# A change to a kernel

A Trainium2 kernel in Tile. Each change is traced through the code before it is run; then its result is given, and at the end why.

## The inputs

The reference program's inputs, by name, type and shape:

~~~text
x: float32 [2, 512, 64, 32]
L0_conv_Wq: float32 [576, 512]
L0_conv_Wk: float32 [576, 512]
L0_conv_Wv: float32 [512, 512]
L0_conv_Wout: float32 [512, 512]
L0_conv_bout: float32 [512]
L1_attn_Wqkv: float32 [512, 1536]
L1_attn_Wout: float32 [512, 512]
L1_attn_bout: float32 [512]
L1_attn_conv_w: float32 [8, 1, 33, 1]
L1_ffn_qidx: int32 [512, 512]
L1_ffn_scales: float32 [4096]
L1_ffn_W: float32 [512, 512]
~~~

## The kernel

This version passes the check below. Parts that the changes do not touch are left out, as marked.

~~~python
from contextlib import ExitStack
import numpy as np
import concourse.bass as bass
import concourse.tile as tile
from concourse import bass_isa, mybir
from concourse._compat import with_exitstack
from concourse.masks import make_identity
F32 = mybir.dt.float32
I32 = mybir.dt.int32
AF = mybir.ActivationFunctionType
ALU = mybir.AluOpType
AX = mybir.AxisListType
P = 128
B, C, H, W = 2, 512, 64, 32
S = H * W
KC = C // P
HEADS, D = 8, 64
NPAIR = HEADS // 2
TB = 512
NTB = S // TB
NST = S // P
LM, POOL = 256, S // 256
PINV_ITERS = 6
KER, HALO = 33, 16
BANDW = P + 2 * HALO + 2 * (P - HALO)
# ... lines 26 to 49 left out
    done=None,
):
    nc = tc.nc
    dram = ctx.enter_context(tc.tile_pool(name="dram", bufs=1, space=bass.MemoryType.DRAM))
    const = ctx.enter_context(tc.tile_pool(name="const", bufs=1))
    small = ctx.enter_context(tc.tile_pool(name="small", bufs=4))
    ps = ctx.enter_context(tc.tile_pool(name="ps", bufs=2, space=bass.MemoryType.PSUM))
    if done is None:
        x1_d = dram.tile([B, C, S], F32, name="x1_d")
        xh_d = dram.tile([B, C, S], F32, name="xh_d")
    else:
        x1_d, xh_d, pooled, pooled_ctx = done
    band_d = dram.tile([HEADS, P * (BANDW + 1)], F32, name="band_d")
    ident = const.tile([P, P], F32, name="ident")
    make_identity(nc, ident)
    mean_w = const.tile([P, P], F32, name="mean_w")
    nc.vector.memset(mean_w, 1.0 / C)
    eps = const.tile([P, 1], F32, name="eps")
    nc.vector.memset(eps, 1e-5)
    b0_sb = const.tile([P, KC], F32, name="b0_sb")
    nc.sync.dma_start(b0_sb, b0)
    b1_sb = const.tile([P, KC], F32, name="b1_sb")
    nc.sync.dma_start(b1_sb, b1)
    def chunked(ap):
        return ap.rearrange("(k p) n -> p k n", p=P)
    def sc_bank(name):
        return ps.tile([P, 512], F32, tag="sc", name=name, bufs=4)
    def pt_bank(name):
        return ps.tile([P, 512], F32, tag="pt", name=name, bufs=2)
    def ms_bank(name):
        return ps.tile([P, 512], F32, tag="ms", name=name, bufs=2)
    def evacuate(i, dst, src):
        if i % 2 == 0:
            nc.vector.tensor_copy(dst, src)
        else:
            nc.scalar.copy(dst, src)
    def weights_of(pool, q_ap, k_ap, n, name):
        p = pool.tile([P, n], F32, tag="p", name=f"p_{name}")
        nch = n // 512
        mx = small.tile([P, nch], F32, tag="mx", name=f"mx_{name}")
# ... lines 90 to 95 left out
        nm = small.tile([P, 1], F32, tag="nm", name=f"nm_{name}")
# ... lines 97 to 100 left out
    def values_of(pool, p, n, v_of, o_ap, name):
        nch = n // P
        pT = pool.tile([P, nch, P], F32, tag="pT", name=f"pT_{name}")
# ... lines 104 to 109 left out
        av = ms_bank(f"av_{name}")
        for c in range(nch):
            nc.tensor.matmul(av[:, : D + 1], lhsT=pT[:, c, :], rhs=v_of(c), start=c == 0, stop=c == nch - 1)
        rs = small.tile([P, 1], F32, tag="rs", name=f"rs_{name}")
        nc.vector.reciprocal(rs, av[:, D : D + 1])
        nc.vector.tensor_scalar(o_ap, av[:, :D], rs, None, ALU.mult)
    def into_columns(o, dst, name):
        ot = ms_bank(f"ot_{name}")
        nc.tensor.transpose(ot[:, :P], o, ident)
        nc.scalar.copy(dst, ot[:, :P])
    def layer_norm(pool, xb, name):
# ... lines 121 to 123 left out
        xn = pool.tile([P, KC, TB], F32, tag="xn", name=f"xn_{name}", bufs=2)
# ... lines 125 to 127 left out
        for k in range(KC):
            sq = pool.tile([P, TB], F32, tag="sq", name=f"sq_{name}_{k}", bufs=2)
            nc.scalar.activation(sq, xn[:, k, :], AF.Square)
            nc.tensor.matmul(var, lhsT=mean_w, rhs=sq, start=k == 0, stop=k == KC - 1)
        rstd = pool.tile([P, TB], F32, tag="rstd", name=f"rstd_{name}", bufs=2)
        nc.scalar.activation(rstd, var, AF.Sqrt, bias=eps, scale=1.0)
# ... lines 134 to 137 left out
    def project(w_of, r_of, nk, dst, scale, i, name):
        pp = sc_bank(f"pp_{name}")
        for k in range(nk):
            nc.tensor.matmul(pp, lhsT=w_of(k), rhs=r_of(k), start=k == 0, stop=k == nk - 1)
        if scale != 1.0:
            nc.scalar.mul(dst, pp, scale)
        else:
            evacuate(i, dst, pp)
    def project_values(pool, x_of, w_of, name):
        v = pool.tile([P, NST, 2, D + 1], F32, tag="v", name=f"v_{name}", bufs=1)
# ... lines 148 to 175 left out
    if done is None:
        pooled_ctx = ExitStack()
        pooled_pool = pooled_ctx.enter_context(tc.tile_pool(name="pooled", bufs=1, side="right"))
        pooled = [pooled_pool.tile([P, KC, LM], F32, name=f"pooled{b}") for b in range(B)]
        with ExitStack() as a_ctx:
            w0 = a_ctx.enter_context(tc.tile_pool(name="w0", bufs=1))
            xpool = a_ctx.enter_context(tc.tile_pool(name="xb0", bufs=5))
            qopool = a_ctx.enter_context(tc.tile_pool(name="qo0", bufs=NPAIR))
            kvpool = a_ctx.enter_context(tc.tile_pool(name="kv0", bufs=1))
            ppool = a_ctx.enter_context(tc.tile_pool(name="p0", bufs=2))
            lnpool = a_ctx.enter_context(tc.tile_pool(name="ln0", bufs=2))
            def load_x(b):
                tiles = []
                for t in range(NTB):
                    xb = xpool.tile([P, KC, TB], F32, tag="xb", name=f"x0_{b}_{t}")
                    nc.sync.dma_start(xb, chunked(x[b])[:, :, t * TB : (t + 1) * TB])
                    tiles.append(xb)
                return tiles
            wq_sb = w0.tile([P, KC + 1, C], F32, name="wq_sb")
            wk_sb = w0.tile([P, KC + 1, C], F32, name="wk_sb")
# ... lines 196 to 199 left out
            emb_sb = w0.tile([P, S], F32, name="emb_sb")
# ... lines 201 to 203 left out
            wv_sb = w0.tile([P, KC, C], F32, name="wv_sb")
            nc.sync.dma_start(wv_sb, chunked(wv0))
            wo0_sb = w0.tile([P, NPAIR, C], F32, name="wo0_sb")
            nc.sync.dma_start(wo0_sb, chunked(wo0))
            for b in range(B):
                if b:
                    xbs = load_x(b)
                qos = []
                for hp in range(NPAIR):
                    cols = slice(hp * P, (hp + 1) * P)
                    qo = qopool.tile([P, S], F32, tag="qo", name=f"qo0_{b}_{hp}")
                    kT = kvpool.tile([P, S], F32, tag="kT", name=f"kT0_{b}_{hp}")
                    qos.append(qo)
                    for t in range(NTB):
                        toks = slice(t * TB, (t + 1) * TB)
                        for w_sb, dst, scale, kind in ((wq_sb, qo, D**-0.5, "q"), (wk_sb, kT, 1.0, "k")):
                            project(
                                lambda k: w_sb[:, k, cols],
                                lambda k: xbs[t][:, k, :] if k < KC else emb_sb[:, toks],
                                KC + 1, dst[:, toks], scale, 0, f"{kind}0_{b}_{hp}_{t}",
                            )
                    v = project_values(
                        kvpool, lambda t: xbs[t], lambda k: wv_sb[:, k, cols], f"0_{b}_{hp}"
                    )
                    def second(i, p, o):
                        qt, h = divmod(i, 2)
                        name = f"0_{b}_{hp}_{qt}_{h}"
                        values_of(ppool, p, S, lambda c: v[:, c, h, :], o[:, h * D : (h + 1) * D], name)
                        if h == 1:
                            into_columns(o, qo[:, qt * P : (qt + 1) * P], name)
                    pending, o = None, None
                    for i in range(2 * NST):
                        qt, h = divmod(i, 2)
                        rows = slice(h * D, (h + 1) * D)
                        if h == 0:
                            o = small.tile([P, P], F32, tag="o", name=f"o0_{b}_{hp}_{qt}", bufs=3)
                        p = weights_of(
                            ppool, qo[rows, qt * P : (qt + 1) * P], kT[rows, :], S, f"0_{b}_{hp}_{qt}_{h}"
                        )
                        if pending is not None:
                            second(*pending)
                        pending = (i, p, o)
                    second(*pending)
                for t in range(NTB):
                    toks = slice(t * TB, (t + 1) * TB)
                    xb = xbs[t]
                    residual_projection(wo0_sb, b0_sb, qos, t, xb, f"0_{b}_{t}")
# ... lines 251 to 253 left out
                    nc.vector.tensor_reduce(
                        pooled[b][:, :, t * (TB // POOL) : (t + 1) * (TB // POOL)],
                        xn.rearrange("p k (m l) -> p k m l", l=POOL),
                        AX.X,
                        ALU.add,
                    )
    keep = ctx.enter_context(tc.tile_pool(name="keep", bufs=1))
    qL = [[keep.tile([P, LM], F32, name=f"qL{b}_{hp}") for hp in range(NPAIR)] for b in range(B)]
    kL = [[keep.tile([P, LM], F32, name=f"kL{b}_{hp}") for hp in range(NPAIR)] for b in range(B)]
    zT_all = keep.tile([P, B * HEADS, 2, LM], F32, name="zT_all")
    band = keep.tile([P, HEADS, BANDW], F32, name="band")
    mT = keep.tile([P, KC, C], F32, name="mT")
    def load_qkv(pool, hp, n, name):
        w = pool.tile([P, KC, n, P], F32, tag="wqkv", name=f"w1_{name}", bufs=2)
        for j in range(n):
            lo = j * HEADS * D + hp * P
            nc.sync.dma_start(w[:, :, j, :], chunked(wqkv[:, lo : lo + P]))
        return w
    with ExitStack() as b_ctx:
        with tc.tile_pool(name="bandrow", bufs=1) as brow:
            rows = brow.tile([P, HEADS, BANDW + 1], F32, name="rows")
            nc.vector.memset(rows, 0.0)
            nc.sync.dma_start(
                rows[:, :, P - HALO : P - HALO + KER], convr.partition_broadcast(P)
            )
            for h in range(HEADS):
                nc.sync.dma_start(band_d[h].rearrange("(p q) -> p q", q=BANDW + 1), rows[:, h, :])
            for h in range(HEADS):
                nc.sync.dma_start(
                    band[:, h, :], band_d[h][: P * BANDW].rearrange("(p q) -> p q", q=BANDW)
                )
        bp = b_ctx.enter_context(tc.tile_pool(name="b1", bufs=1))
        wff_sb = bp.tile([P, KC, C], F32, name="wff_sb")
        nc.sync.dma_start(wff_sb, chunked(wffT))
        sc_sb = bp.tile([P, KC, C // 64], F32, name="sc_sb")
        nc.sync.dma_start(sc_sb, scales)
        wl = bp.tile([P, KC, C], F32, name="wl")
        for k in range(KC):
            qi = bp.tile([P, C], I32, tag="qi", name=f"qi{k}", bufs=1)
            nc.sync.dma_start(qi, qidx[k * P : (k + 1) * P, :])
            qf = bp.tile([P, C], F32, tag="qf", name=f"qf{k}", bufs=2)
            nc.vector.tensor_copy(qf, qi)
            hit = bp.tile([P, C], F32, tag="hit", name=f"neg{k}", bufs=2)
            nc.vector.tensor_scalar(hit, qf, 0.0, float(len(NF4)), ALU.is_lt, ALU.mult)
            nc.vector.tensor_tensor(qf, qf, hit, ALU.add)
            nc.vector.tensor_scalar(qf, qf, 0.0, float(len(NF4) - 1), ALU.max, ALU.min)
            nc.vector.tensor_scalar(wl[:, k, :], qf, 0.0, NF4[0], ALU.is_equal, ALU.mult)
            for i, level in enumerate(NF4):
                if i and level:
                    hit = bp.tile([P, C], F32, tag="hit", name=f"hit{k}_{i}", bufs=2)
                    nc.vector.tensor_scalar(hit, qf, float(i), level, ALU.is_equal, ALU.mult)
                    nc.gpsimd.tensor_tensor(wl[:, k, :], wl[:, k, :], hit, ALU.add)
            for j in range(C // 64):
                blk = wl[:, k, j * 64 : (j + 1) * 64]
                nc.vector.tensor_scalar(blk, blk, sc_sb[:, k, j : j + 1], None, ALU.mult)
        eye = {}
        for val in (7.0, 13.0, 15.0):
            e = bp.tile([P, 2, LM], F32, name=f"eye{int(val)}")
            nc.vector.memset(e, 0.0)
            for k in range(2):
                nc.vector.tensor_scalar(e[:, k, k * P : (k + 1) * P], ident, val, None, ALU.mult)
            eye[val] = e
        X = [bp.tile([P, 2, LM], F32, name=f"X{i}") for i in range(B * HEADS)]
        rsum = bp.tile([P, B * HEADS, 2], F32, name="rsum")
        cmax = bp.tile([P, B * HEADS], F32, name="cmax")
        for hp in range(NPAIR):
            w = load_qkv(bp, hp, 2, f"b_{hp}")
            for b in range(B):
# ... lines 322 to 331 left out
                for h in range(2):
                    idx = b * HEADS + 2 * hp + h
                    rows_h = slice(h * D, (h + 1) * D)
                    sc = sc_bank(f"sc2_{idx}").rearrange("p (t n) -> p t n", n=LM)
                    for t in range(2):
                        nc.tensor.matmul(
                            sc[:, t, :],
                            lhsT=qL[b][hp][rows_h, t * P : (t + 1) * P],
                            rhs=kL[b][hp][rows_h, :],
                            start=True, stop=True,
                        )
                    nm = small.tile([P, 2], F32, tag="nm2", name=f"nm2_{idx}")
                    nc.vector.tensor_reduce(nm, sc, AX.X, ALU.max, negate=True)
                    for t in range(2):
                        nc.scalar.activation(
                            X[idx][:, t, :], sc[:, t, :], AF.Exp, bias=nm[:, t : t + 1], scale=1.0
                        )
                    rs = small.tile([P, 2], F32, tag="rs2", name=f"rs2_{idx}")
                    nc.vector.tensor_reduce(rs, X[idx], AX.X, ALU.add)
                    nc.vector.reciprocal(rs, rs)
                    for t in range(2):
                        nc.vector.tensor_scalar(
                            X[idx][:, t, :], X[idx][:, t, :], rs[:, t : t + 1], None, ALU.mult
                        )
                    nc.vector.tensor_reduce(rsum[:, idx, :], X[idx], AX.X, ALU.add)
                    cs = ms_bank(f"cs_{idx}")
                    for t in range(2):
# ... lines 359 to 362 left out
        rm = bp.tile([P, 1], F32, name="rm")
        nc.vector.tensor_reduce(rm, rsum.rearrange("p a b -> p (a b)"), AX.X, ALU.max)
        rall = bp.tile([P, 1], F32, name="rall")
        nc.gpsimd.partition_all_reduce(rall, rm, P, bass_isa.ReduceOp.max)
        zs = bp.tile([P, 1], F32, name="zs")
        nc.vector.tensor_reduce(zs, cmax, AX.X, ALU.max)
        nc.vector.tensor_scalar(zs, zs, float(C), rall, ALU.mult, ALU.mult)
        nc.vector.tensor_scalar(zs, zs, 1e-12, None, ALU.add)
        nc.vector.reciprocal(zs, zs)
        GRP = 4
        def product(lhsT, rhs, name):
            pr = sc_bank(f"pr_{name}").rearrange("p (t n) -> p t n", n=LM)
            for t in range(2):
                for k in range(2):
                    nc.tensor.matmul(
                        pr[:, t, :], lhsT=lhsT[:, k, t * P : (t + 1) * P], rhs=rhs[:, k, :],
                        start=k == 0, stop=k == 1,
                    )
            return pr
        def transposed(src, tag, name):
            tp = pt_bank(f"tp_{name}").rearrange("p (t n) -> p t n", n=LM)
            for r in range(2):
                for c in range(2):
                    nc.tensor.transpose(tp[:, c, r * P : (r + 1) * P], src[:, r, c * P : (c + 1) * P], ident)
            dst = bp.tile([P, 2, LM], F32, tag=tag, name=f"{tag}_{name}", bufs=GRP)
            nc.scalar.copy(dst, tp)
            return dst
        def minus(val, pr, tag, name):
            dst = bp.tile([P, 2, LM], F32, tag="m", name=f"{tag}_{name}", bufs=GRP + 2)
            nc.vector.scalar_tensor_tensor(dst, pr, -1.0, eye[val], ALU.mult, ALU.add)
            return dst
        for g in range(B * HEADS // GRP):
# ... lines 395 to 397 left out
            for n, i in enumerate(ids):
                z.append(bp.tile([P, 2, LM], F32, tag="z", name=f"z_{i}", bufs=GRP))
                nc.vector.tensor_scalar(z[n], xT[n], zs, None, ALU.mult)
                zT.append(bp.tile([P, 2, LM], F32, tag="zT", name=f"zT_{i}", bufs=GRP))
                nc.vector.tensor_scalar(zT[n], X[i], zs, None, ALU.mult)
            for it in range(PINV_ITERS):
                nm_ = [f"{i}_{it}" for i in ids]
                a, m = [], []
                for n in range(GRP):
                    pr = product(xT[n], z[n], f"a{nm_[n]}")
                    a.append(bp.tile([P, 2, LM], F32, tag="a", name=f"a_{nm_[n]}", bufs=GRP))
# ... lines 409 to 413 left out
                if it < PINV_ITERS - 1:
                    for n in range(GRP):
                        pr = product(zT[n], m[n], f"z{nm_[n]}")
                        z[n] = bp.tile([P, 2, LM], F32, tag="z", name=f"z_{nm_[n]}", bufs=GRP)
                        nc.vector.tensor_scalar(z[n], pr, 0.25, None, ALU.mult)
                    zT = [transposed(z[n], "zT", nm_[n]) for n in range(GRP)]
                else:
                    for n, i in enumerate(ids):
                        pr = product(m[n], zT[n], f"z{nm_[n]}")
                        nc.vector.tensor_scalar(zT_all[:, i], pr, 0.25, None, ALU.mult)
        for m in range(KC):
            mp = sc_bank(f"mp_{m}")
# ... lines 426 to 432 left out
    xhpool = ctx.enter_context(tc.tile_pool(name="xh", bufs=NTB))
    qopool = ctx.enter_context(tc.tile_pool(name="qo1", bufs=NPAIR))
    for b in range(B):
        xhs = []
        for t in range(NTB):
            xh = xhpool.tile([P, KC, TB], F32, tag="xh", name=f"xh_{b}_{t}")
            nc.sync.dma_start(xh, chunked(xh_d[b])[:, :, t * TB : (t + 1) * TB])
            xhs.append(xh)
        qos = []
        with ExitStack() as c_ctx:
            w1 = c_ctx.enter_context(tc.tile_pool(name=f"w1_{b}", bufs=2))
            kvpool = c_ctx.enter_context(tc.tile_pool(name=f"kv1_{b}", bufs=1))
            ppool = c_ctx.enter_context(tc.tile_pool(name=f"p1_{b}", bufs=2))
            for hp in range(NPAIR):
                w = load_qkv(w1, hp, 3, f"c_{b}_{hp}")
                qo = qopool.tile([P, S], F32, tag="qo", name=f"qo1_{b}_{hp}")
                kT = kvpool.tile([P, S], F32, tag="kT", name=f"kT1_{b}_{hp}")
                qos.append(qo)
                for j, (dst, scale, kind) in enumerate(((qo, D**-0.5, "q"), (kT, 1.0, "k"))):
                    for t in range(NTB):
                        project(
                            lambda k: w[:, k, j, :], lambda k: xhs[t][:, k, :], KC,
                            dst[:, t * TB : (t + 1) * TB], scale, 0, f"{kind}1_{b}_{hp}_{t}",
                        )
                v = project_values(kvpool, lambda t: xhs[t], lambda k: w[:, k, 2, :], f"1_{b}_{hp}")
                y = kvpool.tile([P, 2, 2, D], F32, tag="y", name=f"y_{b}_{hp}", bufs=2)
                def second3(i, p):
                    h, t = divmod(i, 2)
                    values_of(ppool, p, S, lambda c: v[:, c, h, :], y[:, h, t, :], f"3_{b}_{hp}_{i}")
                pending = None
                for i in range(4):
                    h, t = divmod(i, 2)
                    rows_h = slice(h * D, (h + 1) * D)
                    p = weights_of(
                        ppool, qL[b][hp][rows_h, t * P : (t + 1) * P], kT[rows_h, :], S, f"3_{b}_{hp}_{i}"
                    )
                    if pending is not None:
                        second3(*pending)
                    pending = (i, p)
                second3(*pending)
                u = kvpool.tile([P, 2, 2, D + 1], F32, tag="u", name=f"u_{b}_{hp}", bufs=2)
                nc.gpsimd.memset(u[:, :, :, D : D + 1], 1.0)
# ... lines 475 to 485 left out
                def first1(i):
                    p = ppool.tile([P, 2, 2, LM], F32, tag="p", name=f"p1_{b}_{hp}_{i}")
                    nm = small.tile([P, 2, 2], F32, tag="nm4", name=f"nm1_{b}_{hp}_{i}")
                    for h in range(2):
                        rows_h = slice(h * D, (h + 1) * D)
                        sc = sc_bank(f"sc1_{b}_{hp}_{i}_{h}").rearrange("p (t n) -> p t n", n=LM)
                        for t in range(2):
                            st = 2 * i + t
                            nc.tensor.matmul(
                                sc[:, t, :], lhsT=qo[rows_h, st * P : (st + 1) * P],
                                rhs=kL[b][hp][rows_h, :], start=True, stop=True,
                            )
                        nc.vector.tensor_reduce(nm[:, h, :], sc, AX.X, ALU.max, negate=True)
                        for t in range(2):
                            nc.scalar.activation(
# ... lines 501 to 503 left out
                def second1(i, p):
                    pT = ppool.tile([P, 2, 2, 2, P], F32, tag="pT", name=f"pT1_{b}_{hp}_{i}")
# ... lines 506 to 511 left out
                    for t in range(2):
                        st = 2 * i + t
                        name = f"1_{b}_{hp}_{st}"
                        acc = ms_bank(f"acc_{name}")
                        av = acc[:, : 2 * (D + 1)].rearrange("p (h d) -> p h d", h=2)
                        conv = acc[:, 256 : 256 + P]
                        near = [c for c in (st - 1, st, st + 1) if 0 <= c < NST]
                        for h in range(2):
                            for c in near:
# ... lines 521 to 527 left out
                        for h in range(2):
                            for c in range(2):
                                nc.tensor.matmul(
                                    av[:, h, :], lhsT=pT[:, h, t, c, :], rhs=u[:, h, c, :],
                                    start=c == 0, stop=c == 1,
                                )
                        o = small.tile([P, P], F32, tag="o", name=f"o_{name}", bufs=3)
                        nc.scalar.copy(o, conv)
                        rs = small.tile([P, 2, 1], F32, tag="rs3", name=f"rs_{name}")
                        nc.vector.reciprocal(rs, av[:, :, D : D + 1])
                        for h in range(2):
                            oh = o[:, h * D : (h + 1) * D]
                            nc.vector.scalar_tensor_tensor(
                                oh, av[:, h, :D], rs[:, h, :], oh, ALU.mult, ALU.add
                            )
                        into_columns(o, qo[:, st * P : (st + 1) * P], name)
                pending = None
                for i in range(NST // 2):
                    p = first1(i)
                    if pending is not None:
                        second1(*pending)
                    pending = (i, p)
                second1(*pending)
        with ExitStack() as d_ctx:
            w2 = d_ctx.enter_context(tc.tile_pool(name=f"w2_{b}", bufs=1))
            xpool = d_ctx.enter_context(tc.tile_pool(name=f"xb1_{b}", bufs=3))
            lnpool = d_ctx.enter_context(tc.tile_pool(name=f"ln1_{b}", bufs=2))
            wo1_sb = w2.tile([P, NPAIR, C], F32, name=f"wo1_sb{b}")
            nc.sync.dma_start(wo1_sb, chunked(wo1))
            for t in range(NTB):
                toks = slice(t * TB, (t + 1) * TB)
                xb = xpool.tile([P, KC, TB], F32, tag="xb", name=f"x1_{b}_{t}")
                nc.sync.dma_start(xb, chunked(x1_d[b])[:, :, toks])
                residual_projection(wo1_sb, b1_sb, qos, t, xb, f"1_{b}_{t}")
                xn = layer_norm(lnpool, xb, f"1_{b}_{t}")
                for m in range(KC):
                    fp = sc_bank(f"fp_{b}_{t}_{m}")
                    for k in range(KC):
                        nc.tensor.matmul(
                            fp, lhsT=mT[:, k, m * P : (m + 1) * P], rhs=xn[:, k, :],
                            start=k == 0, stop=k == KC - 1,
                        )
                    nc.vector.tensor_tensor(xb[:, m, :], fp, xb[:, m, :], ALU.add)
                nc.gpsimd.dma_start(chunked(out[b])[:, :, toks], xb)
SAFE = 60.0
@with_exitstack
def layer0(
    ctx: ExitStack,
    tc: tile.TileContext,
    x: bass.AP,
    freq: bass.AP,
    time: bass.AP,
    wq0: bass.AP,
    wk0: bass.AP,
    wv0: bass.AP,
# ... lines 583 to 588 left out
):
    nc = tc.nc
    const = ctx.enter_context(tc.tile_pool(name="const0", bufs=1))
    small = ctx.enter_context(tc.tile_pool(name="small0", bufs=2))
    ps = ctx.enter_context(tc.tile_pool(name="ps0", bufs=2, space=bass.MemoryType.PSUM))
    wpool = ctx.enter_context(tc.tile_pool(name="wf0", bufs=1))
    xpool = ctx.enter_context(tc.tile_pool(name="xf0", bufs=NTB))
    epool = ctx.enter_context(tc.tile_pool(name="ef0", bufs=1))
    qopool = ctx.enter_context(tc.tile_pool(name="qof0", bufs=NPAIR + 1))
    kvpool = ctx.enter_context(tc.tile_pool(name="kvf0", bufs=2))
    ppool = ctx.enter_context(tc.tile_pool(name="pf0", bufs=4))
    apool = ctx.enter_context(tc.tile_pool(name="af0", bufs=2))
    lpool = ctx.enter_context(tc.tile_pool(name="lf0", bufs=1))
    def chunked(ap):
        return ap.rearrange("(k p) n -> p k n", p=P)
    def bank(name):
        return ps.tile([P, 512], F32, tag="pp", name=name)
    mean_w = const.tile([P, P], F32, name="mean_wf")
    nc.vector.memset(mean_w, 1.0 / C)
    ones = const.tile([P, D], F32, name="ones_f")
    nc.vector.memset(ones, 1.0)
    halves = const.tile([P, P], F32, name="halves_f")
    nc.vector.memset(halves, 0.0)
    nc.vector.memset(halves[:D, :D], 1.0)
    nc.vector.memset(halves[D:, D:], 1.0)
    eps = const.tile([P, 1], F32, name="eps_f")
    nc.vector.memset(eps, 1e-5)
    b0_sb = const.tile([P, KC], F32, name="b0_f")
    nc.sync.dma_start(b0_sb, b0)
    bound = const.tile([P, B * NPAIR], F32, name="bound0")
    femb = const.tile([32, H], F32, name="femb")
    nc.sync.dma_start(femb, freq)
    temb = const.tile([32, W], F32, name="temb")
    nc.sync.dma_start(temb, time)
    w_sb, we = {}, {}
    for kind, w in (("q", wq0), ("k", wk0)):
        w_sb[kind] = wpool.tile([P, KC, C], F32, name=f"w{kind}_f")
        nc.sync.dma_start(w_sb[kind], chunked(w[:C, :]))
        we[kind] = wpool.tile([32, 2, C], F32, name=f"we{kind}_f")
        nc.sync.dma_start(we[kind], w[C:, :].rearrange("(s p) n -> p s n", p=32))
    def load_x(b):
        tiles = []
        for t in range(NTB):
            xb = xpool.tile([P, KC, TB], F32, tag="xb", name=f"xf_{b}_{t}")
            nc.sync.dma_start(xb, chunked(x[b])[:, :, t * TB : (t + 1) * TB])
            tiles.append(xb)
        return tiles
    xbs = load_x(0)
    wv_sb = wpool.tile([P, KC, C], F32, name="wv_f")
    nc.sync.dma_start(wv_sb, chunked(wv0))
    wo_sb = wpool.tile([P, NPAIR, C], F32, name="wo_f")
    nc.sync.dma_start(wo_sb, chunked(wo0))
    class Heads:
        def __init__(self, b, hp, xbs):
            self.b, self.hp, self.xbs = b, hp, xbs
            self.name = f"f0_{b}_{hp}"
        def units(self):
            cols = slice(self.hp * P, (self.hp + 1) * P)
            xbs = self.xbs
            self.q = qopool.tile([P, S], F32, tag="qo", name=f"q_{self.name}")
            self.k = kvpool.tile([P, S], F32, tag="k", name=f"k_{self.name}")
            self.v = kvpool.tile([P, NST, P], F32, tag="v", name=f"v_{self.name}")
            def embedded(kind):
                fp = bank(f"fp_{kind}_{self.name}")
                nc.tensor.matmul(fp[:, :H], lhsT=we[kind][:, 0, cols], rhs=femb, start=True, stop=True)
                nc.tensor.matmul(fp[:, H : H + W], lhsT=we[kind][:, 1, cols], rhs=temb, start=True, stop=True)
                ft = small.tile([P, H + W], F32, tag="ft", name=f"ft_{kind}_{self.name}")
                nc.vector.tensor_copy(ft, fp[:, : H + W])
                e = epool.tile([P, H, W], F32, tag="e", name=f"e_{kind}_{self.name}")
                nc.gpsimd.tensor_tensor(
                    e,
                    ft[:, :H].unsqueeze(2).to_broadcast([P, H, W]),
                    ft[:, H:].unsqueeze(1).to_broadcast([P, H, W]),
                    ALU.add,
                )
                return e.rearrange("p h w -> p (h w)")
            def project(kind, dst, e, t):
                toks = slice(t * TB, (t + 1) * TB)
                pp = bank(f"pp_{kind}_{self.name}_{t}")
                for k in range(KC):
                    nc.tensor.matmul(
                        pp, lhsT=w_sb[kind][:, k, cols], rhs=xbs[t][:, k, :], start=k == 0, stop=k == KC - 1
                    )
                nc.vector.tensor_tensor(dst[:, toks], pp, e[:, toks], ALU.add)
            def values(t):
                vp = bank(f"vp_{self.name}_{t}")
                for j in range(4):
                    for k in range(KC):
                        nc.tensor.matmul(
                            vp[:, j * P : (j + 1) * P],
                            lhsT=xbs[t][:, k, j * P : (j + 1) * P],
                            rhs=wv_sb[:, k, cols],
                            start=k == 0,
                            stop=k == KC - 1,
                        )
                nc.scalar.copy(self.v[:, 4 * t : 4 * t + 4, :], vp.rearrange("p (j d) -> p j d", d=P))
            for kind, dst in (("q", self.q), ("k", self.k)):
                e = embedded(kind)
                yield
                for t in range(NTB):
                    project(kind, dst, e, t)
                    yield
            for t in range(NTB):
                values(t)
                yield
            big = small.tile([P, 2], F32, tag="big", name=f"big_{self.name}")
            for i, m in enumerate((self.q, self.k)):
                nc.vector.tensor_reduce(big[:, i : i + 1], m, AX.X, ALU.max, apply_absolute_value=True)
            i = self.b * NPAIR + self.hp
            nc.vector.tensor_tensor(bound[:, i : i + 1], big[:, :1], big[:, 1:], ALU.mult)
            yield
        N_UNITS = 15
    def summed(a, name):
        s = ppool.tile([P, 2, TB], F32, tag="p", name=f"s_{name}")
        nc.gpsimd.tensor_tensor(s, a[:, :2, :], a[:, 2:, :], ALU.add)
        nc.gpsimd.tensor_tensor(s[:, 0, :], s[:, 0, :], s[:, 1, :], ALU.add)
        return s[:, 0, :]
    def finish_units(b, oTs):
        for t in range(NTB):
            toks = slice(t * TB, (t + 1) * TB)
            name = f"f0_{b}_{t}"
            xb = lpool.tile([P, KC, TB], F32, tag="xr", name=f"xr_{name}")
            nc.sync.dma_start(xb, chunked(x[b])[:, :, toks])
            for m in range(KC):
                yp = bank(f"yp_{name}_{m}")
                for k in range(NPAIR):
                    nc.tensor.matmul(
# ... lines 716 to 721 left out
                nc.vector.scalar_tensor_tensor(
                    xb[:, m, :], yp, b0_sb[:, m : m + 1], xb[:, m, :], ALU.add, ALU.add
                )
                yield
            nc.gpsimd.dma_start(chunked(x1_d[b])[:, :, toks], xb)
            total = summed(xb, f"x{name}")
            mean = bank(f"mean_{name}")
            nc.tensor.matmul(mean, lhsT=mean_w, rhs=total, start=True, stop=True)
            xn = lpool.tile([P, KC, TB], F32, tag="xn", name=f"xn_{name}")
            nc.vector.tensor_tensor(
                xn, xb, mean.unsqueeze(1).to_broadcast([P, KC, TB]), ALU.subtract
            )
            yield
            sq = ppool.tile([P, 2, TB], F32, tag="p", name=f"sq_{name}")
            sq2 = ppool.tile([P, 2, TB], F32, tag="p", name=f"sq2_{name}")
            nc.gpsimd.tensor_tensor(sq, xn[:, :2, :], xn[:, :2, :], ALU.mult)
            nc.gpsimd.tensor_tensor(sq2, xn[:, 2:, :], xn[:, 2:, :], ALU.mult)
            nc.gpsimd.tensor_tensor(sq, sq, sq2, ALU.add)
            var = bank(f"var_{name}")
            for j in range(2):
                nc.tensor.matmul(var, lhsT=mean_w, rhs=sq[:, j, :], start=j == 0, stop=j == 1)
            rstd = apool.tile([P, TB], F32, tag="rstd", name=f"rstd_{name}", bufs=1)
            nc.scalar.activation(rstd, var, AF.Sqrt, bias=eps, scale=1.0)
            nc.vector.reciprocal(rstd, rstd)
            nc.gpsimd.tensor_tensor(
                xn, xn, rstd.unsqueeze(1).to_broadcast([P, KC, TB]), ALU.mult
            )
            nc.gpsimd.dma_start(chunked(xh_d[b])[:, :, toks], xn)
            nc.vector.tensor_reduce(
                pooled[b][:, :, t * (TB // POOL) : (t + 1) * (TB // POOL)],
                xn.rearrange("p k (m l) -> p k m l", l=POOL),
                AX.X,
                ALU.add,
            )
            yield
    N_FINISH = NTB * (KC + 2)
    def attention(hd, filler, n_filler):
        steps = [(t, c) for t in range(NTB) for c in range(NST)]
        av, acc, done = None, None, 0
        def scores(t, c):
            sc = ps.tile([P, 2, TB], F32, tag="sc", name=f"sc_{hd.name}_{t}_{c}")
            for h in range(2):
                rows = slice(h * D, (h + 1) * D)
                nc.tensor.matmul(
                    sc[:, h, :],
                    lhsT=hd.k[rows, c * P : (c + 1) * P],
                    rhs=hd.q[rows, t * TB : (t + 1) * TB],
                    start=True,
                    stop=True,
                )
            p = ppool.tile([P, 2, TB], F32, tag="p", name=f"p_{hd.name}_{t}_{c}")
            nc.scalar.activation(p, sc, AF.Exp, scale=D**-0.5)
            return p
        pending = None
        first = None
        for i in range(len(steps) + 1):
            p = scores(*steps[i]) if i < len(steps) else None
            if pending is not None:
                (t, c), pp = pending
                if c == 0:
                    av = ps.tile([P, TB], F32, tag="av", name=f"av_{hd.name}_{t}")
                    acc = apool.tile([P, 2, TB], F32, tag="acc", name=f"acc_{hd.name}_{t}")
                for h in range(2):
                    half = slice(h * D, (h + 1) * D)
                    nc.tensor.matmul(
                        av[half, :], lhsT=hd.v[:, c, half], rhs=pp[:, h, :], start=c == 0, stop=c == NST - 1
                    )
                if c == 0:
                    first = pp
                else:
                    nc.vector.tensor_tensor(acc, first if c == 1 else acc, pp, ALU.add)
                if c == NST - 1:
                    rs = bank(f"rs_{hd.name}_{t}")
                    for h in range(2):
                        nc.tensor.matmul(
                            rs[h * D : (h + 1) * D, :], lhsT=ones, rhs=acc[:, h, :], start=True, stop=True
                        )
                    rinv = apool.tile([P, TB], F32, tag="rinv", name=f"rinv_{hd.name}_{t}", bufs=1)
                    nc.vector.reciprocal(rinv, rs)
                    nc.vector.tensor_tensor(hd.q[:, t * TB : (t + 1) * TB], av, rinv, ALU.mult)
            pending = (steps[i], p) if p is not None else None
            while done * len(steps) < n_filler * (i + 1) and next(filler, filler) is not filler:
                done += 1
        for _ in filler:
            pass
    def chain(*gens):
        for g in gens:
            yield from g
    todo = [(b, hp) for b in range(B) for hp in range(NPAIR)]
    cur = Heads(0, 0, xbs)
    for _ in cur.units():
# ... lines 813 to 815 left out
    for n, (b, hp) in enumerate(todo):
        nxt, fillers, n_fill = None, [], 0
        if n + 1 < len(todo):
            nb, nhp = todo[n + 1]
            if nb != b:
                xbs = load_x(nb)
            nxt = Heads(nb, nhp, xbs)
        if finish is not None:
            fillers.append(finish)
            n_fill += N_FINISH
            finish = None
        if nxt is not None:
            fillers.append(nxt.units())
            n_fill += Heads.N_UNITS
# ... lines 830 to 835 left out
    for _ in finish:
        pass
    bp = bank("bp_f0")
    nc.tensor.matmul(bp[:, : B * NPAIR], lhsT=halves, rhs=bound, start=True, stop=True)
    ok = small.tile([P, B * NPAIR], F32, name="ok_f0")
    nc.vector.tensor_scalar(ok, bp[:, : B * NPAIR], D**-0.5, SAFE, ALU.mult, ALU.is_lt)
    oks = small.tile([P, 1], F32, name="oks_f0")
    nc.vector.tensor_reduce(oks, ok, AX.X, ALU.min)
    nc.vector.tensor_scalar(oks, oks, -1.0, 1.0, ALU.mult, ALU.add)
    nc.gpsimd.partition_all_reduce(bad, oks, P, bass_isa.ReduceOp.max)
@with_exitstack
def conv_attn_hybrid(
    ctx: ExitStack,
    tc: tile.TileContext,
    x: bass.AP,
    emb: bass.AP,
    freq: bass.AP,
    time: bass.AP,
    wq0: bass.AP,
    wk0: bass.AP,
# ... lines 856 to 859 left out
):
    nc = tc.nc
    dram = ctx.enter_context(tc.tile_pool(name="dram_f", bufs=1, space=bass.MemoryType.DRAM))
    keep = ctx.enter_context(tc.tile_pool(name="keep_f", bufs=1))
    x1_d = dram.tile([B, C, S], F32, name="x1_fd")
    xh_d = dram.tile([B, C, S], F32, name="xh_fd")
    bad = keep.tile([P, 1], F32, name="bad")
    bad_i = keep.tile([P, 1], I32, name="bad_i")
    pooled_ctx = ExitStack()
    pooled_pool = pooled_ctx.enter_context(tc.tile_pool(name="pooled_f", bufs=1, side="right"))
    pooled = [pooled_pool.tile([P, KC, LM], F32, name=f"pooled_f{b}") for b in range(B)]
    layer0(tc, x, freq, time, wq0, wk0, wv0, wo0, b0, x1_d, xh_d, pooled, bad)
    nc.vector.tensor_copy(bad_i, bad)
    general = (x, emb, wq0, wk0, wv0, wo0, b0) + rest
    general_path(tc, *general, done=(x1_d, xh_d, pooled, pooled_ctx))
    again = nc.values_load(bad_i[:1, :1])
    with tc.If(again > 0):
        general_path(tc, *general)
def _embedding():
# ... lines 879 to 883 left out
    ln_x = ln_x.reshape(H, nf).T * np.arange(1, nf + 1, dtype=f)[:, None]
    freq = np.stack([np.cos(ln_x), np.sin(ln_x)], axis=1).reshape(2 * nf, H)
    nt = 16
    k = np.arange(0, nt, dtype=f) + f(0.5)
    xs = np.arange(0, nt * W, dtype=f).reshape(W, nt).T
    theta = k[:, None] * xs / f(W * nt) * f(6.283185307179586)
    time = np.stack([np.cos(theta), np.sin(theta)], axis=1).reshape(2 * nt, W)
    return np.concatenate([np.repeat(freq, W, axis=1), np.tile(time, (1, H))], axis=0).astype(f)
def _layout(i):
    per_partition = lambda a: a.reshape(KC, P, -1).transpose(1, 0, 2)
    emb = _embedding()
    return {
        "x": i["x"].reshape(B, C, S),
        "emb": emb,
        "freq": emb[:32, ::W],
        "time": emb[32:, :W],
        "wq0": i["L0_conv_Wq"],
        "wk0": i["L0_conv_Wk"],
# ... lines 902 to 912 left out
def kernel(**inputs):
# ... lines 914 to 917 left out
    for name, a in _layout({k: np.asarray(v) for k, v in inputs.items()}).items():
        a = np.ascontiguousarray(a)
        arrays[f"in_{name}_dram"] = a
        args.append(
            nc.dram_tensor(f"in_{name}_dram", a.shape, mybir.dt.from_np(a.dtype), kind="ExternalInput").ap()
        )
    args.append(nc.dram_tensor("out_0_dram", (B, C, S), F32, kind="ExternalOutput").ap())
# ... lines 925 to 929 left out
~~~

## The check

Each version is built for the chip and then run in the instruction-level simulator with its race detector on. The run must end, and the outputs must be finite and agree with the reference within bounds. A version can fail by a data race, a semaphore race, a deadlock, NaN or inf, wrong values, a read of memory that it has not written, or a refusal by the build. The simulator fills memory that was never written with NaN and refuses most reads of bytes that still belong to an earlier tile. Tile gives a tile its slot at its first write; tiles of one tag take their slots in the order in which the code first writes them, while other ready work may be reordered; a deadlock over slots is found when the kernel is built.

## Change 1, to the kernel above

~~~diff
--- before.py
+++ after.py
@@ -570,6 +570,7 @@
                     nc.vector.tensor_tensor(xb[:, m, :], fp, xb[:, m, :], ALU.add)
                 nc.gpsimd.dma_start(chunked(out[b])[:, :, toks], xb)
 SAFE = 60.0
+GROUP = 2
 @with_exitstack
 def layer0(
     ctx: ExitStack,
@@ -596,7 +597,7 @@
     epool = ctx.enter_context(tc.tile_pool(name="ef0", bufs=1))
     qopool = ctx.enter_context(tc.tile_pool(name="qof0", bufs=NPAIR + 1))
     kvpool = ctx.enter_context(tc.tile_pool(name="kvf0", bufs=2))
-    ppool = ctx.enter_context(tc.tile_pool(name="pf0", bufs=4))
+    ppool = ctx.enter_context(tc.tile_pool(name="pf0", bufs=5))
     apool = ctx.enter_context(tc.tile_pool(name="af0", bufs=2))
     lpool = ctx.enter_context(tc.tile_pool(name="lf0", bufs=1))
     def chunked(ap):
@@ -616,16 +617,15 @@
     b0_sb = const.tile([P, KC], F32, name="b0_f")
     nc.sync.dma_start(b0_sb, b0)
     bound = const.tile([P, B * NPAIR], F32, name="bound0")
-    femb = const.tile([32, H], F32, name="femb")
-    nc.sync.dma_start(femb, freq)
-    temb = const.tile([32, W], F32, name="temb")
-    nc.sync.dma_start(temb, time)
+    emb_sb = const.tile([64, H], F32, name="emb_f")
+    nc.sync.dma_start(emb_sb[:32, :], freq)
+    nc.sync.dma_start(emb_sb[32:, :W], time)
     w_sb, we = {}, {}
     for kind, w in (("q", wq0), ("k", wk0)):
         w_sb[kind] = wpool.tile([P, KC, C], F32, name=f"w{kind}_f")
         nc.sync.dma_start(w_sb[kind], chunked(w[:C, :]))
-        we[kind] = wpool.tile([32, 2, C], F32, name=f"we{kind}_f")
-        nc.sync.dma_start(we[kind], w[C:, :].rearrange("(s p) n -> p s n", p=32))
+        we[kind] = wpool.tile([64, C], F32, name=f"we{kind}_f")
+        nc.sync.dma_start(we[kind], w[C:, :])
     def load_x(b):
         tiles = []
         for t in range(NTB):
@@ -650,8 +650,8 @@
             self.v = kvpool.tile([P, NST, P], F32, tag="v", name=f"v_{self.name}")
             def embedded(kind):
                 fp = bank(f"fp_{kind}_{self.name}")
-                nc.tensor.matmul(fp[:, :H], lhsT=we[kind][:, 0, cols], rhs=femb, start=True, stop=True)
-                nc.tensor.matmul(fp[:, H : H + W], lhsT=we[kind][:, 1, cols], rhs=temb, start=True, stop=True)
+                nc.tensor.matmul(fp[:, :H], lhsT=we[kind][:32, cols], rhs=emb_sb[:32, :], start=True, stop=True)
+                nc.tensor.matmul(fp[:, H : H + W], lhsT=we[kind][32:, cols], rhs=emb_sb[32:, :W], start=True, stop=True)
                 ft = small.tile([P, H + W], F32, tag="ft", name=f"ft_{kind}_{self.name}")
                 nc.vector.tensor_copy(ft, fp[:, : H + W])
                 e = epool.tile([P, H, W], F32, tag="e", name=f"e_{kind}_{self.name}")
@@ -740,7 +740,7 @@
             var = bank(f"var_{name}")
             for j in range(2):
                 nc.tensor.matmul(var, lhsT=mean_w, rhs=sq[:, j, :], start=j == 0, stop=j == 1)
-            rstd = apool.tile([P, TB], F32, tag="rstd", name=f"rstd_{name}", bufs=1)
+            rstd = apool.tile([P, TB], F32, tag="rinv", name=f"rstd_{name}", bufs=1)
             nc.scalar.activation(rstd, var, AF.Sqrt, bias=eps, scale=1.0)
             nc.vector.reciprocal(rstd, rstd)
             nc.gpsimd.tensor_tensor(
@@ -772,35 +772,39 @@
             p = ppool.tile([P, 2, TB], F32, tag="p", name=f"p_{hd.name}_{t}_{c}")
             nc.scalar.activation(p, sc, AF.Exp, scale=D**-0.5)
             return p
-        pending = None
+        def values(step, pp):
+            nonlocal av, acc, first
+            t, c = step
+            if c == 0:
+                av = ps.tile([P, TB], F32, tag="av", name=f"av_{hd.name}_{t}")
+                acc = apool.tile([P, 2, TB], F32, tag="acc", name=f"acc_{hd.name}_{t}")
+            for h in range(2):
+                half = slice(h * D, (h + 1) * D)
+                nc.tensor.matmul(
+                    av[half, :], lhsT=hd.v[:, c, half], rhs=pp[:, h, :], start=c == 0, stop=c == NST - 1
+                )
+            if c == 0:
+                first = pp
+            else:
+                nc.vector.tensor_tensor(acc, first if c == 1 else acc, pp, ALU.add)
+            if c == NST - 1:
+                rs = bank(f"rs_{hd.name}_{t}")
+                for h in range(2):
+                    nc.tensor.matmul(
+                        rs[h * D : (h + 1) * D, :], lhsT=ones, rhs=acc[:, h, :], start=True, stop=True
+                    )
+                rinv = apool.tile([P, TB], F32, tag="rinv", name=f"rinv_{hd.name}_{t}", bufs=1)
+                nc.vector.reciprocal(rinv, rs)
+                nc.vector.tensor_tensor(hd.q[:, t * TB : (t + 1) * TB], av, rinv, ALU.mult)
         first = None
-        for i in range(len(steps) + 1):
-            p = scores(*steps[i]) if i < len(steps) else None
-            if pending is not None:
-                (t, c), pp = pending
-                if c == 0:
-                    av = ps.tile([P, TB], F32, tag="av", name=f"av_{hd.name}_{t}")
-                    acc = apool.tile([P, 2, TB], F32, tag="acc", name=f"acc_{hd.name}_{t}")
-                for h in range(2):
-                    half = slice(h * D, (h + 1) * D)
-                    nc.tensor.matmul(
-                        av[half, :], lhsT=hd.v[:, c, half], rhs=pp[:, h, :], start=c == 0, stop=c == NST - 1
-                    )
-                if c == 0:
-                    first = pp
-                else:
-                    nc.vector.tensor_tensor(acc, first if c == 1 else acc, pp, ALU.add)
-                if c == NST - 1:
-                    rs = bank(f"rs_{hd.name}_{t}")
-                    for h in range(2):
-                        nc.tensor.matmul(
-                            rs[h * D : (h + 1) * D, :], lhsT=ones, rhs=acc[:, h, :], start=True, stop=True
-                        )
-                    rinv = apool.tile([P, TB], F32, tag="rinv", name=f"rinv_{hd.name}_{t}", bufs=1)
-                    nc.vector.reciprocal(rinv, rs)
-                    nc.vector.tensor_tensor(hd.q[:, t * TB : (t + 1) * TB], av, rinv, ALU.mult)
-            pending = (steps[i], p) if p is not None else None
-            while done * len(steps) < n_filler * (i + 1) and next(filler, filler) is not filler:
+        pending = []
+        for i in range(0, len(steps) + 1, GROUP):
+            group = steps[i : i + GROUP]
+            made = [(step, scores(*step)) for step in group]
+            for step, pp in pending:
+                values(step, pp)
+            pending = made
+            while done * len(steps) < n_filler * (i + GROUP) and next(filler, filler) is not filler:
                 done += 1
         for _ in filler:
             pass
~~~

### Trace

1. The hunks, in order.
- `GROUP = 2`: a constant.
- `ppool` tag `p` ([P, 2, TB] fp32, 4096 B per partition) goes from 4 to 5 slots.
- `femb` and `temb` merge into `emb_sb` [64, H]: `freq` goes to partitions 0-31, `time` to partitions 32-63, columns :32. `we[kind]` goes from [32, 2, C] to [64, C].
- `embedded`: the second matmul now reads partitions 32-63 of `we` and `emb_sb`. Both matmuls still write bank `fp` (tag `pp`).
- `rstd` moves to tag `rinv`, `bufs=1`, shared with `rinv`.
- `attention`: the value stage becomes `values`, and scores run in groups of two. It touches `p`, `sc`, `av`, `acc`, `rinv`, `pp` and the filler pacing.

2. Space, per partition. `p` adds 4096 B. The `rstd` tag goes away and frees 2048 B. Each `we` shrinks from 2·512·4 = 4096 B to 2048 B, which frees 4096 B for the pair. `femb` plus `temb` (256 + 128 B) become 256 B. The net change is about −2 KiB. PSUM is `pp` 2 banks, `sc` 2×2 banks and `av` 2 banks, 8 in all, unchanged. There is no space refusal.

3. Are unwritten bytes of `emb_sb` read? The writers are `dma_start(emb_sb[:32, :], freq)` ([32, 64]) and `dma_start(emb_sb[32:, :W], time)` ([32, 32]). Columns 32-63 of partitions 32-63 are never written. The readers are `emb_sb[:32, :]` and `emb_sb[32:, :W]`, exactly the written areas, so the hole stays untouched.

4. Do the weight rows still match? The old `(s p) n -> p s n` with p=32 put row C+p at s=0 and row C+32+p at s=1, so `w[C:, :]` has 64 rows. The new plain load puts row C+r on partition r. `[:32]` is the old s=0 and `[32:]` is the old s=1. The products are the same numbers.

5. Are the new operands legal? In the second matmul `lhsT=we[kind][32:, cols]` and `rhs=emb_sb[32:, :W]` both start at partition 32, with K=32, M=128, N=32. The Trainium skill, TensorE: Matmul & The Clock Gate, takes the row of the tile position from the operands' start partition, at 0/32/64/96. Start 32 is allowed. The same page says that matmuls in distinct row groups run concurrently, starting a few ns apart.

6. The neighbours on TensorE. The two lines are consecutive:
- `matmul(fp[:, :H], lhsT=we[kind][:32, cols], rhs=emb_sb[:32, :], ...)`: row tile 0, PSUM partitions 0-127, columns 0-63.
- `matmul(fp[:, H : H + W], lhsT=we[kind][32:, cols], rhs=emb_sb[32:, :W], ...)`: row tile 32, partitions 0-127, columns 64-95.

`fp = bank(...)` is one [P, 512] fp32 tile, so one 2 KiB bank. Both writes cover all four quadrants of it. Before the change both matmuls read from partition 0 and ran in one row tile, one after the other.

Do two row tiles now write one bank × quadrant at once? The Trainium skill, PSUM — Partial Sum Buffer, states that different row tiles may not access the same bank at the same time and that software must synchronise them. It reports the collision error for two such writes at 4 or more fp32 columns. These have 64 and 32 columns. Disjoint columns do not help, since the unit of conflict is bank × quadrant.

What orders them? Matmuls start and finish in program order, but that does not make the second start after the first has finished. Tile gives two TensorE instructions queue order only, which does not cover these two row tiles. No read of `fp`, no wait and no other matmul stands between the two lines. `tensor_copy(ft, fp[:, : H + W])` comes after both. This is an unordered pair of accesses to one PSUM bank. It is first met in `cur.units()` for `Heads(0, 0, xbs)`, kind "q", before any attention step, and it recurs 16 times.

7. Does the passing code contain a pair that contradicts step 6? In `scores` the row tiles 0 and 64 write `sc[:, 0, :]` and `sc[:, 1, :]`, 2 KiB each, so separate banks. `av[half, :]` differs by column tile and quadrant. In `sc2` and `first1` each `h` takes its own `sc_bank`. All printed cases keep row tiles in separate banks, so `fp` is the only exception.

8. The grouped loop. There are 4·16 = 64 steps and i = 0, 2, …, 64.
- i=0: scores (0,0), (0,1); nothing pending.
- i=2: scores (0,2), (0,3); values (0,0), (0,1). `first = pp` at c=0, and c=1 writes `acc = first + pp`.
- i=16: scores (1,0), (1,1); values (0,14), (0,15), which overwrite `hd.q[:, 0:512]`. The last score reading those columns was (0,15), traced at i=14.
- i=64: `steps[64:66]` is empty; values (3,14), (3,15).

Every step is valued once and in order. `nonlocal first` binds because `first = None` is assigned in `attention` before the first call.

9. Slots of `p`. During `made`, two pending and two new tiles are live, which is 4. `first` is released at c=1 in the same group as c=0. Filler runs after `values`, with 2 tiles live. `summed` writes `s`, and the `mean` matmul reads it before the `yield`. `sq` and `sq2` are both read within their unit, for a peak of 4. No filler `p` tile lives across a `yield`, so 5 slots are enough. `sc` has 2 slots, and each is freed by its Exp, which needs only a `p` slot freed by values traced earlier. No cycle forms.

10. The shared tag `rinv`, one slot, with both tiles [P, TB] fp32. `rstd` is written by the Sqrt and last read by `tensor_tensor(xn, xn, rstd…)` with no `yield` between. `rinv` is written by `reciprocal(rinv, rs)` and last read on the next line. The lifetimes never interleave in code order, so each first write waits on a release traced earlier.

11. Filler pacing. The condition is `done * 64 < n_filler * (i + 2)`. With n_filler = 15 + 24 = 39, i=0 runs 2 units, and by i=62 all 39 have run. `for _ in filler` drains any rest, so `nxt.q`, `k` and `v` are complete before the next attention. Lines 830-835, which call `attention`, are left out.

12. Weighing. Space, operands, indices, slots and pacing all close. The one open fault is step 6: row tiles 0 and 32 write bank `fp` back to back with nothing but queue order between them. It is in the instruction stream on every schedule and comes with the first `embedded` call. The forecast is a data race in the form of a PSUM bank conflict.

Verdict before the run: it fails with a data race (chance of passing: 17 in 100).

### Result

The version failed with a data race.

~~~text
PsumBankConflict: PSUM bank conflict (core 0): PE WRITE(fp_q_f0_0_0_141) and the earlier PE WRITE(fp_q_f0_0_0_141) both use PSUM bank 0, partitions 0-31, and nothing orders them: the earlier instruction is PE instruction #1 and engine PE is only synchronized with PE instructions through #0. PSUM collision: two Tensor Engine matmuls from different row tiles (stationary operands at SBUF partitions 0 and 32, tiling mode 32x128) write the same PSUM bank quadrant (partitions 0-127 and 0-127) without ordering. The PE array runs different row tiles of one tiling mode concurrently; on trn2 this is NRT error 1004 (PSUM_COLLISION) at 4 or more fp32 columns per matmul and silently wrong sums at 1-2 columns.
Prior Instruction I-142 :  PE Matmult wait:S[DMAHW1_49]>=16 out=[dt.float32@fp_q_f0_0_0_141_set:[[512, 128], [1, 64]]] in=[dt.float32@emb_f_115_set:[[64, 32], [1, 64]], dt.float32@weq_f_120_set:[[512, 32], [1, 128]]] start_tensor_calc=True stop_tensor_calc=True tile_size=(32, 128) tile_position=(0, 0)  update:S[PE_49]++1
Current Instruction I-143 :  PE Matmult wait:S[DMAHW2_49]>=16 out=[dt.float32@fp_q_f0_0_0_141_set+64:[[512, 128], [1, 32]]] in=[dt.float32@emb_f_115_set+2048:[[64, 32], [1, 32]], dt.float32@weq_f_120_set+16384:[[512, 32], [1, 128]]] start_tensor_calc=True stop_tensor_calc=True tile_size=(32, 128) tile_position=(32, 0)  update:S[PE_49]++1
~~~

## Trying a fix

Step 6 found this fault. I-142 and I-143 are the two matmuls of `embedded`, at row tiles 0 and 32, both into `fp_q_f0_0_0_141`, PSUM bank 0. The repair gives each row tile its own bank; both merged loads can then stay.

~~~diff
--- before.py
+++ after.py
@@ -652,7 +652,9 @@
                 fp = bank(f"fp_{kind}_{self.name}")
                 nc.tensor.matmul(fp[:, :H], lhsT=we[kind][:32, cols], rhs=emb_sb[:32, :], start=True, stop=True)
-                nc.tensor.matmul(fp[:, H : H + W], lhsT=we[kind][32:, cols], rhs=emb_sb[32:, :W], start=True, stop=True)
+                tp = bank(f"tp_{kind}_{self.name}")
+                nc.tensor.matmul(tp[:, :W], lhsT=we[kind][32:, cols], rhs=emb_sb[32:, :W], start=True, stop=True)
                 ft = small.tile([P, H + W], F32, tag="ft", name=f"ft_{kind}_{self.name}")
-                nc.vector.tensor_copy(ft, fp[:, : H + W])
+                nc.vector.tensor_copy(ft[:, :H], fp[:, :H])
+                nc.vector.tensor_copy(ft[:, H:], tp[:, :W])
                 e = epool.tile([P, H, W], F32, tag="e", name=f"e_{kind}_{self.name}")
                 nc.gpsimd.tensor_tensor(
~~~

Row tile 0 writes `fp` and row tile 32 writes `tp`. Both tiles are live together, so they hold different slots. Tag `pp` has exactly two, and PSUM stays at 8 banks. No other `pp` tile lives across a `yield`, so both slots come free from readers traced earlier. The copies fill all 96 columns of `ft`. What could still fail is something hidden in the grouped loop or the shared `rinv` slot; steps 8 to 11 make that unlikely. Chance of passing: 88 in 100.

The patched version passed the check.

The run confirms that separate banks for the two row tiles clear the race, and that nothing hidden behind it fails in the simulator; the patched version was not run on a chip. The patch cures the fault and keeps both merged loads. It adds a second copy on VectorE per call of `embedded`, and `fp` and `tp` fill both `pp` slots. Step 7 lists the other printed row-tile pairs, already in separate banks.

## Why change 1 failed

The deciding rule is in the Trainium skill, PSUM — Partial Sum Buffer: different row tiles may not access one bank at the same time, and software must order them. In the original kernel both matmuls read from partition 0, one row tile, where queue order sufficed.

The fault would also show on a chip (not run): that page reports error 1004 for such writes at 4 or more fp32 columns.

The trace in hindsight. Step 6 decided it, and the message bears out its pair, columns and first site. One slip is in step 6: "it recurs 16 times" should read 16 times in all, the first included, since 8 `Heads` of two kinds make 16 pairs. Steps 7 and 11 rested partly on left-out lines, in `weights_of`, `second1` and the call of `attention`. The trace named no second fault. The patched version keeps `GROUP`, the five `p` slots and the shared `rinv` tag, and its pass agrees with steps 8 to 11 in the simulator, though no run tested these hunks alone.

To carry over. When a change moves a small-K matmul's operands to another start partition, or its output to another bank, check whether a matmul from a different row tile writes the same PSUM bank and quadrant with no wait between the two. Disjoint columns and queue order do not separate them when the two row tiles are of one tiling mode.
